# A change to a kernel

A Trainium2 kernel in Tile for eight cores. Each change is traced through the code before it is run; then its result is given, and at the end why.

## The inputs

From the reference program:

~~~python
kernel_name = 'mk_prb_d1_jaxref_r8_d39e0a'
~~~

The reference program's inputs, by name, type and shape, before any split over the cores:

~~~text
L0_attn_x: bfloat16 [4, 1024, 128]
L0_attn_w_qkv: bfloat16 [384, 128]
L0_attn_w_proj: bfloat16 [128, 128]
L0_attn_b_proj: bfloat16 [128]
L0_attn_rpe_q_table: bfloat16 [16, 8, 63]
L0_attn_rpe_k_table: bfloat16 [16, 8, 63]
L0_attn_rpe_v_table: bfloat16 [16, 63, 8]
L0_ffn_gate_w: bfloat16 [64, 128]
L0_ffn_gate_b: bfloat16 [64]
L0_ffn_w1: bfloat16 [64, 88, 128]
L0_ffn_w2: bfloat16 [64, 128, 88]
L0_ffn_w3: bfloat16 [64, 88, 128]
L0_ffn_ws1: bfloat16 [176, 128]
L0_ffn_ws2: bfloat16 [128, 176]
L0_ffn_ws3: bfloat16 [176, 128]
~~~

## The kernel

This version passes the check below. Parts that the changes do not touch are left out, as marked.

~~~python
import numpy as np
import concourse.bass as bass
import concourse.tile as tile
from concourse import mybir
BF = mybir.dt.bfloat16
F32 = mybir.dt.float32
I32 = mybir.dt.int32
U32 = mybir.dt.uint32
ACTF = mybir.ActivationFunctionType
ALU = mybir.AluOpType
AX = mybir.AxisListType
SCALE = 8 ** -0.5
EPS = 1e-5
GROUPS = [list(range(8))]
LOW, HIGH = 1e-28, 1e34
FULL = 2304
SAFE = 70.0 ** 2 / 3.0
def input_shard_spec():
    eight = ("core_a", "core_b", "hbm")
    return {
        "L0_ffn_w1": (eight, None, None),
        "L0_ffn_w2": (eight, None, None),
        "L0_ffn_w3": (eight, None, None),
    }
def units_of_bank(b):
    if b == 0:
        return [(J, J, 1, 128 * J, 0) for J in range(4)]
    if b == 1:
        return [(J, J - 1, 1, 128 * (J - 1), 0) for J in range(1, 5)]
    if b == 2:
        return [(0, 1, 1, 0, 1), (1, 2, 1, 128, 1), (2, 3, 1, 256, 1), (0, 3, 1, 384, 1)]
    if b == 3:
        return [(0, 2, 1, 0, 1), (1, 3, 1, 128, 1), (2, 0, 1, 256, 0), (3, 1, 1, 384, 0)]
    if b == 4:
        return [(3, 0, 1, 0, 0), (4, 0, 3, 128, 0)]
    return [(b, 0, 4, 0, 0)]
VIDX = {(0, J): J for J in range(8)}
VIDX.update({(1, J): 8 + J for J in range(3)})
def kernel(tc, ins, outs):
    nc = tc.nc
    V, S, G, T, Y = nc.vector, nc.scalar, nc.gpsimd, nc.tensor, nc.sync
# ... lines 42 to 45 left out
    def mm(o, l, r, start=False):
        T.matmul(o, lhsT=l, rhs=r, start=start, stop=True, skip_group_check=True)
    def view(t, offset, dims):
        a = t[:]
        return bass.AP(a.tensor, offset, [list(a.ap[0])] + [list(d) for d in dims])
    def flat(t):
        return t[:].rearrange("p a b -> p (a b)")
    with (
        tc.sbuf_pool(name="const", bufs=1) as C,
# ... lines 55 to 59 left out
        tc.tile_pool(name="dram", bufs=1, space=bass.MemoryType.DRAM) as D,
    ):
        def banks(*shapes):
            t = PS.tile([128, 2, 512], F32, name="bk", tag="s", bufs=3)
            res = []
            for k_, shape in enumerate(shapes):
                a = t[:shape[0], k_, 0:int(np.prod(shape[1:]))]
                res.append(a.rearrange("p (a b) -> p a b", a=shape[1]) if len(shape) == 3 else a)
            return res
        def bank(shape=(128, 512)):
            return banks(shape)[0]
        def single(name):
            return PM.tile([128, 512], F32, name=name, tag="m")
        xt = C.tile([128, 8, 128], BF, name="xt")
        Y.dma_start(out=xt[:, 0:4], in_=x[bass.ds(pid * 512, 512), :].rearrange("(p t) c -> p t c", t=4))
        S.dma_start(out=xt[:, 4:8], in_=x[bass.ds((pid // 2) * 1024 + (1 - half) * 512, 512), :].rearrange("(p t) c -> p t c", t=4))
        wqkv = C.tile([128, 3, 128], BF, name="wqkv")
        Y.dma_start(out=wqkv[:], in_=ins["L0_attn_w_qkv"][:, :].rearrange("(a p) c -> p a c", p=128))
        rk_in = C.tile([128, 63], BF, name="rk_in")
        S.dma_start(out=rk_in[:], in_=ins["L0_attn_rpe_k_table"][:, :, :].rearrange("h d m -> (h d) m"))
        rq_in = C.tile([128, 63], BF, name="rq_in")
        Y.dma_start(out=rq_in[:], in_=ins["L0_attn_rpe_q_table"][:, :, :].rearrange("h d m -> (h d) m"))
        rv_ap = ins["L0_attn_rpe_v_table"][:, :, :]
        rvn = C.tile([128, 2, 128], BF, name="rvn")
        for j in range(2):
            S.dma_start(out=rvn[:, j].rearrange("p (h d) -> p h d", d=8), in_=rv_ap[:, 62 * j, :][None].to_broadcast([128, 16, 8]))
        rv_in = C.tile([16, 63, 8], BF, name="rv_in")
        Y.dma_start(out=rv_in[:], in_=rv_ap)
        gw_in = C.tile([64, 128], BF, name="gw_in")
        Y.dma_start(out=gw_in[:], in_=ins["L0_ffn_gate_w"][:, :])
        gb = C.tile([128, 64], BF, name="gb")
        Y.dma_start(out=gb[:], in_=ins["L0_ffn_gate_b"][None, :].to_broadcast([128, 64]))
        wp_in = C.tile([128, 128], BF, name="wp_in")
        bp_in = C.tile([1, 128], BF, name="bp_in")
        ws1_in = C.tile([88, 2, 128], BF, name="ws1_in")
        ws3_in = C.tile([88, 2, 128], BF, name="ws3_in")
        ws2_in = C.tile([128, 176], BF, name="ws2_in")
        w1_in = C.tile([88, 8, 128], BF, name="w1_in")
        w3_in = C.tile([88, 8, 128], BF, name="w3_in")
        w2_in = C.tile([128, 8, 88], BF, name="w2_in")
        def late_loads():
            Y.dma_start(out=wp_in[:], in_=ins["L0_attn_w_proj"][:, :])
            Y.dma_start(out=bp_in[:], in_=ins["L0_attn_b_proj"][None, :])
            Y.dma_start(out=ws1_in[:], in_=ins["L0_ffn_ws1"][:, :].rearrange("(a p) c -> p a c", p=88))
            Y.dma_start(out=ws3_in[:], in_=ins["L0_ffn_ws3"][:, :].rearrange("(a p) c -> p a c", p=88))
            Y.dma_start(out=ws2_in[:], in_=ins["L0_ffn_ws2"][:, :])
            Y.dma_start(out=w1_in[:], in_=ins["L0_ffn_w1"][:, :, :].rearrange("e i c -> i e c"))
            Y.dma_start(out=w3_in[:], in_=ins["L0_ffn_w3"][:, :, :].rearrange("e i c -> i e c"))
            Y.dma_start(out=w2_in[:], in_=ins["L0_ffn_w2"][:, :, :].rearrange("e d i -> d e i"))
        def iota(shape, pattern, base, cm, name, dt=F32):
            t_ = C.tile(shape, dt, name=name)
            G.iota(t_[:], pattern, base=base, channel_multiplier=cm, allow_small_or_imprecise_dtypes=True)
            return t_
        def zero(t, eng=None):
            a = t[:]
            if len(a.shape) == 3:
                a = a.rearrange("p a b -> p (a b)")
            elif len(a.shape) == 4:
                a = a.rearrange("p a b c -> p (a b c)")
            (eng or G).memset(a.bitcast(U32), 0)
        warm = C.tile([128, 512], BF, name="warm")
        G.memset(warm[:].bitcast(U32), 0)
        def dummies(n):
            pw = single("pw")
            for _ in range(n):
                mm(pw[:], warm[:, 0:128], warm[:], start=True)
        iopi = iota([128, 1], [[0, 1]], 0, 1, "iopi", I32)
        iop = iota([128, 1], [[0, 1]], 0, 1, "iop")
        iof = iota([128, 128], [[1, 128]], 0, 0, "iof")
        odd_tab = iota([128, 8], [[0, 4], [1, 2]], 0, 0, "odd_tab")
        pid_tab = iota([128, 8], [[1, 8]], 0, 0, "pid_tab")
        rtab = C.tile([128, 5, 32], F32, name="rtab")
# ... lines 132 to 138 left out
        vvs = C.tile([128, 11, 16, 32], BF, name="vv")
        ones2 = float(np.array([0x3F803F80], np.uint32).view(np.float32)[0])
        G.memset(vvs[:, 4:8].rearrange("p a b c -> p (a b c)").bitcast(F32), ones2)
        io16 = C.tile([128, 512], BF, name="io16", tag="sN")
        G.iota(io16[:], [[0, 32], [1, 16]], base=0, channel_multiplier=0, allow_small_or_imprecise_dtypes=True)
        tq_p = C.tile([128, 320], BF, name="tq_p")
        tk_p = C.tile([128, 288], BF, name="tk_p")
        zero(tq_p)
        zero(tk_p)
        G.memset(vvs[:, 0:4].rearrange("p a b c -> p (a b c)").bitcast(F32), ones2)
        G.memset(vvs[:, 8:11].rearrange("p a b c -> p (a b c)").bitcast(F32), ones2)
        kds = [C.tile([128, 4, 34, 32], BF, name=f"kd{i}") for i in range(2)]
        qds = [C.tile([128, 4, 512], BF, name=f"qd{i}") for i in range(2)]
        zero(kds[0])
        pv = PB.tile([16, 320, 8], BF, name="pv", tag="big", bufs=1)
        G.memset(pv[:].rearrange("h u d -> h (u d)").bitcast(U32), 0)
        bts = [C.tile([128, 16, 32], BF, name=f"bt{i}") for i in range(2)]
        kA, qA, tqs, tks, tvs, E = {}, {}, {}, {}, {}, {}
        arr, wA = {}, {}
        ORDERED = {mybir.EngineType.PE, mybir.EngineType.DVE, mybir.EngineType.Activation, mybir.EngineType.SP, mybir.EngineType.Pool}
        with tc.manual_schedule(engines=ORDERED):
            for nm in ("k", "q"):
                arr[nm] = C.tile([128, 16, 32], BF, name="arr_" + nm, tag={"k": "sG", "q": "sH"}[nm])
                zero(arr[nm], V)
            onesr = C.tile([1, 128], BF, name="onesr")
            V.memset(onesr[:], 1.0)
            ones128 = C.tile([128, 1], BF, name="ones128")
            V.memset(ones128[:], 1.0)
            bad = C.tile([128, 4, 16], BF, name="bad")
            odd = C.tile([128, 2], F32, name="odd")
            V.tensor_copy(odd[:, 0:1], odd_tab[:, bass.ds(pid, 1)])
            natp = C.tile([128, 1], F32, name="natp")
# ... lines 171 to 174 left out
            pint = C.tile([128, 4], I32, name="pint")
            for j, (op_, val) in enumerate(((ALU.bitwise_and, 31), (ALU.arith_shift_right, 3), (ALU.bitwise_and, 7), (ALU.bitwise_and, 63))):
                V.tensor_scalar(pint[:, j:j + 1], iopi[:], val, None, op0=op_)
            perm = C.tile([128, 128], BF, name="perm")
            V.tensor_scalar(perm[:], iof[:], natp[:], None, op0=ALU.is_equal)
            pf = C.tile([128, 4], F32, name="pf")
            V.tensor_copy(pf[:], pint[:])
            r31, pdiv8, pmod8, pmod64 = (pf[:, j:j + 1] for j in range(4))
            ident = C.tile([128, 128], BF, name="ident")
            V.tensor_scalar(ident[:], iof[:], iop[:], None, op0=ALU.is_equal)
            hm = C.tile([128, 16], F32, name="hm")
            V.tensor_scalar(hm[:], iof[:, :16], pdiv8, None, op0=ALU.is_equal)
            V.tensor_scalar(arr["k"][:, :, 0:8], iof[:].rearrange("p (h d) -> p h d", d=8), iop[:], None, op0=ALU.is_equal)
            def rsqrt(va, n, name, fill=(), steps=3):
                fill = list(fill)
                def other():
                    if fill:
                        fill.pop(0)()
                yi = C.tile([128, n], I32, name=name + "_yi")
                V.tensor_scalar(yi[:], va.bitcast(I32), 1, None, op0=ALU.logical_shift_right)
                other()
                y = C.tile([128, n], F32, name=name + "_y")
                V.tensor_scalar(y[:].bitcast(I32), yi[:], -1, 0x5F3759DF, op0=ALU.mult, op1=ALU.add)
                other()
                for k_ in range(steps):
                    y = newton(y, va, n, f"{name}{k_}", other)
                while fill:
                    other()
                return y
            def newton(y, va, n, name, other=lambda: None):
                t_ = C.tile([128, n], F32, name=name + "_t")
                V.scalar_tensor_tensor(t_[:], y[:], -0.5, y[:], op0=ALU.mult, op1=ALU.mult)
                other()
                V.tensor_tensor(t_[:], t_[:], va, op=ALU.mult)
                other()
                y2 = C.tile([128, n], F32, name=name + "_y")
                V.scalar_tensor_tensor(y2[:], t_[:], 1.5, y[:], op0=ALU.add, op1=ALU.mult)
                other()
                return y2
            def norm(src, n, name, fill=(), steps=3):
                st = C.tile([128, n, 6], F32, name=name + "_st")
                mv = C.tile([128, n, 2], F32, name=name + "_mv")
                for t in range(n):
                    V.bn_stats(st[:, t], src[t])
                for t in range(n):
                    V.bn_aggr(mv[:, t], st[:, t])
                va = C.tile([128, n], F32, name=name + "_va")
                V.tensor_scalar(va[:], mv[:, :, 1], EPS, None, op0=ALU.add)
                return mv, va, rsqrt(va[:], n, name, fill, steps)
            rk = C.tile([128, 63], F32, name="rk")
            rq = C.tile([128, 63], F32, name="rq")
            blend = {}
            def eff1(nm, src):
                blend[nm] = C.tile([128, 63], F32, name=nm + "_t")
                V.tensor_scalar(blend[nm][:], src[:], is_even, None, op0=ALU.mult)
            def eff2(nm, src, dst):
                V.scalar_tensor_tensor(dst[:], src[:, ::-1], is_odd, blend[nm][:], op0=ALU.mult, op1=ALU.add)
            def arow(nm, row, tab, m):
                V.tensor_scalar(arr[nm][:, :, row], hm[:], tab[:, m:m + 1], SCALE, op0=ALU.mult, op1=ALU.mult)
            oh32 = C.tile([128, 32], F32, name="oh32")
            rtmp = C.tile([128, 5, 32], F32, name="rtmp")
            rowi = C.tile([128, 5], F32, name="rowi")
            fill = [
                lambda: V.tensor_scalar(arr["q"][:, :, 0:8], iof[:].rearrange("p (h d) -> p h d", d=8), iop[:], SCALE, op0=ALU.is_equal, op1=ALU.mult),
                lambda: eff1("rq", rq_in), lambda: eff1("rk", rk_in), lambda: eff2("rq", rq_in, rq), lambda: eff2("rk", rk_in, rk),
                lambda: arow("k", 8, rq, 0), lambda: arow("k", 9, rq, 62), lambda: arow("q", 10, rk, 62), lambda: arow("q", 11, rk, 0),
# ... lines 241 to 244 left out
            kon, qm0, qc0, qm1, qc1 = (rowi[:, j:j + 1] for j in range(5))
            dummies(9)
            wT = C.tile([128, 3, 128], BF, name="wT")
            pT = bank((128, 4, 128))
            for i in range(3):
                mm(pT[:, i], wqkv[:, i], ident[:], start=(i == 0))
            S.copy(wT[:], pT[:, 0:3])
            dummies(12)
            mv, va, rs = norm([xt[:, t] for t in range(8)], 8, "ln", fill, 2)
            nmr = C.tile([128, 8], F32, name="nmr")
            V.scalar_tensor_tensor(nmr[:], mv[:, :, 0], -1.0, rs[:], op0=ALU.mult, op1=ALU.mult)
            xnb = C.tile([128, 1024], BF, name="xnb", tag="sA")
            for t in (4, 5, 6):
                S.activation(xnb[:, t * 128:t * 128 + 128], xt[:, t], ACTF.Identity, scale=rs[:, t:t + 1], bias=nmr[:, t:t + 1])
            for t in (7, 0, 1, 2, 3):
                V.tensor_scalar(xnb[:, t * 128:t * 128 + 128], xt[:, t], mv[:, t, 0:1], rs[:, t:t + 1], op0=ALU.subtract, op1=ALU.mult)
            pA = bank((128, 2, 128))
            for j, (nm, i) in enumerate((("k", 1), ("q", 0))):
                mm(pA[:, j], wqkv[:, i], flat(arr[nm])[:, 0:128], start=(j == 0))
            wA0 = C.tile([128, 2, 128], BF, name="wA0")
            S.copy(wA0[:], pA[:])
            def wslice(nm, g):
                return wA0[:, {"k": 0, "q": 1}[nm]] if g == 0 else wA[nm][:, g * 128 - 128:g * 128]
            def weights_qk():
                ps = banks((128, 384), (128, 384))
                for p_, (nm, i) in zip(ps, (("k", 1), ("q", 0))):
                    mm(p_, wqkv[:, i], flat(arr[nm])[:, 128:512], start=True)
                for p_, nm in zip(ps, ("k", "q")):
                    wA[nm] = C.tile([128, 384], BF, name="wA_" + nm)
                    S.copy(wA[nm][:], p_)
            xnT = C.tile([128, 1024], BF, name="xnT")
            dummies(2)
            for hf in (1, 0):
                pt_ = bank((128, 4, 128))
                for t in range(4):
                    slot = (half * (3 - 2 * t) + (t + 4 * hf)) * 128
                    mm(pt_[:, t], xnb[:, bass.ds(slot, 128)], perm[:], start=(t == 0))
                (S.copy if hf else V.tensor_copy)(xnT[:, hf * 512:hf * 512 + 512].rearrange("p (q t) -> p q t", t=4), pt_.rearrange("p t q -> p q t"))
            def project(g, hf):
                if hf:
                    kA[g] = PB.tile([128, 1024], BF, name="kA", bufs=2)
                    qA[g] = PB.tile([128, 2, 512], BF, name="qA", bufs=2)
                    pk, pq = (bank(), single("pq")[:]) if g == 0 else banks((128, 512), (128, 512))
                else:
                    pk = bank()
                mm(pk, wslice("k", g), xnT[:, hf * 512:hf * 512 + 512], start=True)
                if hf:
                    mm(pq, wslice("q", g), xnT[:, 0:512], start=True)
                S.activation(kA[g][:, hf * 512:hf * 512 + 512], pk, ACTF.Identity, bias=kon)
                if hf:
                    V.tensor_scalar(qA[g][:, 0], pq, qm0, qc0, op0=ALU.mult, op1=ALU.add)
                    V.tensor_scalar(qA[g][:, 1, 128:512], pq[:, 128:512], qm1, qc1, op0=ALU.mult, op1=ALU.add)
        k8_d = D.tile([8, 16, 544], BF, name="k8_d")
        q8_d = D.tile([8, 16, 512], BF, name="q8_d")
        k8 = C.tile([128, 544], BF, name="k8", tag="sD")
        q8 = C.tile([128, 512], BF, name="q8", tag="sE")
        tq_d = D.tile([8, 16, 320], BF, name="tq_d")
        tk_d = D.tile([8, 16, 288], BF, name="tk_d")
        mask16 = C.tile([128, 512], BF, name="mask16")
        sel = C.tile([128, 32], BF, name="sel")
        def near_k():
            pa, pb = banks((128, 512), (128, 32))
            mm(pa, wT[:, 1], xnT[:, 0:512], start=True)
            mm(pb, wT[:, 1], xnT[:, 512:544], start=True)
            V.tensor_copy(k8[:, 0:512], pa)
            V.tensor_copy(k8[:, 512:544], pb)
            Y.dma_start(out=k8_d[:].rearrange("d h n -> h d n"), in_=k8[:, 0:544])
        def near_q():
            p_ = bank()
            mm(p_[:], wT[:, 0], xnT[:, 0:512], start=True)
            V.tensor_scalar(q8[:], p_[:], SCALE, None, op0=ALU.mult)
            Y.dma_start(out=q8_d[:].rearrange("d h n -> h d n"), in_=q8[:])
        with tc.manual_schedule(engines=ORDERED):
            dummies(2)
# ... lines 319 to 321 left out
            rs = newton(rs, va[:], 8, "ln2")
            for t in range(4):
                E["xn32", t] = C.tile([128, 128], F32, name=f"xn32_{t}", tag=f"sx{t}")
                G.tensor_scalar(E["xn32", t][:], xt[:, t], mv[:, t, 0:1], rs[:, t:t + 1], op0=ALU.subtract, op1=ALU.mult)
        def near_tables():
            V.tensor_scalar(tk_p[:, 127:188], rq[:, 1:62], rq[:, 0:1], SCALE, op0=ALU.subtract, op1=ALU.mult)
# ... lines 328 to 334 left out
            l15 = C.tile([128, 1], F32, name="l15")
# ... lines 336 to 338 left out
        def expand(g, masks=True):
            krep = PB.tile([128, 4, 544], BF, name="krep", bufs=1)
            qrep = PB.tile([128, 4, 512], BF, name="qrep", bufs=1)
            tqs[g] = PB.tile([128, 4, 320], BF, name="tqx", bufs=2)
            tks[g] = PB.tile([128, 4, 288], BF, name="tkx", bufs=2)
            for dst, d_, n, step in ((krep, k8_d, 544, 0), (qrep, q8_d, 512, 0), (tks[g], tk_d, 288, 1), (tqs[g], tq_d, 320, 1)):
                a = d_[:]
                m = 4 * n - 16 * step
                src = bass.AP(a.tensor, a.offset + 4 * g * n, [[step, 16], [16 * n, 8], [1, m]])
                Y.dma_start(out=flat(dst)[:, 0:m], in_=src)
            E["krep", g], E["qrep", g] = krep, qrep
        def mask_k(g):
            kd, krep = kds[g % 2], E["krep", g]
            V.tensor_tensor(kd[:, :, :, 0:16], krep[:].rearrange("p h (b l) -> p h b l", l=16), mask16[:, 0:16].unsqueeze(1).unsqueeze(1).to_broadcast([128, 4, 34, 16]), op=ALU.mult)
        def mask_q(g):
            qd, qrep = qds[g % 2], E["qrep", g]
            V.tensor_tensor(qd[:], qrep[:], mask16[:].unsqueeze(1).to_broadcast([128, 4, 512]), op=ALU.mult)
        rvt = C.tile([128, 2, 128], F32, name="rvt", tag="sI")
        rvrow = C.tile([128, 2, 128], F32, name="rvrow", tag="sJ")
        def value_rows():
            V.tensor_scalar(rvt[:], rvn[:, ::-1], is_even, None, op0=ALU.mult)
            V.scalar_tensor_tensor(rvrow[:], rvn[:], is_odd, rvt[:], op0=ALU.mult, op1=ALU.add)
        def values(side, J0, n):
            p_ = single("pvr")[:].rearrange("p (a b) -> p a b", a=4)
            for k_ in range(n):
                J = J0 + k_
                mm(p_[:, k_], xnT[:, J * 128:J * 128 + 128], wT[:, 2], start=(k_ == 0))
            i = VIDX[(side, J0)]
            V.tensor_tensor(vvs[:, i:i + n, :, 0:8], p_[:, 0:n].rearrange("p n (h d) -> p n h d", d=8), rvrow[:, side].rearrange("p (h d) -> p h d", d=8).unsqueeze(1).to_broadcast([128, n, 16, 8]), op=ALU.add)
        pv_d = D.tile([16, 320, 8], BF, name="pv_d")
        def value_tables():
            rv_t = C.tile([16, 63, 8], F32, name="rv_t", tag="sL")
            V.tensor_scalar(rv_t[:], rv_in[:], is_even[:16], None, op0=ALU.mult)
            rv = C.tile([16, 63, 8], F32, name="rv", tag="sM")
            V.scalar_tensor_tensor(rv[:], rv_in[:, ::-1, :], is_odd[:16], rv_t[:], op0=ALU.mult, op1=ALU.add)
            G.tensor_tensor(pv[:, 97:158], rv[:, 1:62], rv[:, 62:63].to_broadcast([16, 61, 8]), op=ALU.subtract)
            G.tensor_tensor(pv[:, 0:97], rv[:, 0:1].to_broadcast([16, 97, 8]), rv[:, 62:63].to_broadcast([16, 97, 8]), op=ALU.subtract)
            G.tensor_tensor(pv[:, 287:317], rv[:, 1:31], rv[:, 0:1].to_broadcast([16, 30, 8]), op=ALU.subtract)
            Y.dma_start(out=pv_d[:], in_=pv[:])
            for i in range(2):
                zero(bts[i])
            zero(kds[1])
        def load_tv(g):
            a = pv_d[:]
            tvs[g] = PB.tile([128, 4, 190, 8], BF, name="tvx", bufs=2)
            src = bass.AP(a.tensor, a.offset + 4 * g * 320 * 8, [[8, 128], [320 * 8, 4], [1, 190 * 8]])
            Y.dma_start(out=tvs[g][:].rearrange("p h u d -> p h (u d)"), in_=src)
        pidf = C.tile([128, 1], F32, name="pidf")
        ident32 = C.tile([128, 128], F32, name="ident32")
        upper = C.tile([128, 128], BF, name="upper")
        asel = C.tile([128, 4, 128], BF, name="asel")
        def late_constants():
            V.tensor_copy(pidf[:], pid_tab[:, bass.ds(pid, 1)])
            V.tensor_scalar(ident32[:], iof[:], iop[:], None, op0=ALU.is_equal)
            V.tensor_scalar(upper[:], iof[:], iop[:], None, op0=ALU.is_ge)
        def proj_constants():
            zero(asel, V)
            V.tensor_scalar(asel[:].rearrange("p g (h r) -> p (g h) r", r=32)[:, :, 0:8], iof[:].rearrange("p (h d) -> p h d", d=8), iop[:], None, op0=ALU.is_equal)
        def token_numbers():
            E["u32t"] = u32t = C.tile([128, 32], F32, name="u32t")
            G.tensor_scalar(u32t[:], iof[:, :32], r31, None, op0=ALU.is_ge)
            E["slot_e"] = iota([128, 2, 128], [[2, 2], [1, 2], [0, 64]], 0, 0, "slot_e")
            E["e_of"] = iota([128, 4], [[2, 4]], 0, 0, "e_of")
            E["iob"] = iob = C.tile([128, 512], BF, name="iob", tag="sN")
            G.iota(iob[:], [[1, 512]], base=-256, channel_multiplier=0, allow_small_or_imprecise_dtypes=True)
        wpP = C.tile([128, 4, 128], BF, name="wpP")
        oT = [C.tile([128, 2, 512], BF, name=f"oT{g}") for g in range(4)]
        def scores(items, ps):
            uns = [units_of_bank(b) for b, h in items]
            for n in range(4):
                for k_, (b, h) in enumerate(items):
                    if n < len(uns[k_]):
                        J, it, nit, col, side = uns[k_][n]
                        g, r = h // 4, 32 * (h % 4)
                        mm(ps[k_][:, col:col + 128 * nit], kA[g][r:r + 32, J * 128:J * 128 + 128], qA[g][r:r + 32, side, it * 128:(it + nit) * 128], start=(n == 0))
        def op(grp, n, o, l, r, start=False):
            return (grp, max(n, 60), lambda: mm(o, l, r, start=start))
# ... lines 416 to 423 left out
            def kb(grp, col, n, jb, sec, c):
                if full:
                    return
                blk = view(kd, (hh * 34 + jb) * 32 + 16 * sec, [[1, 32]])
                ops.append(op(grp, n, ps[32 * grp:32 * grp + 32, col:col + n], blk, tk[:, hh, c:c + n]))
            def qb(cb, c, t0, nt):
                if full:
                    mm(p4[:, 0:nt, 16 * cb:16 * cb + 16], tq[:, hh, c:c + 128], qh[:, t0:t0 + nt, cb, :])
# ... lines 432 to 451 left out
        def value_ops(b, h, pr, av, started):
            ops = []
            r = 32 * (h % 4)
            for J, it, nit, col, side in units_of_bank(b):
                ops.append(op(h % 4, 128 * nit, av[r:r + 32, it * 128:(it + nit) * 128], vvs[:, VIDX[(side, J)], h, :], pr[:, col:col + 128 * nit], start=(h not in started)))
                started.add(h)
            return ops
        def table_ops(h, P, te):
            t4 = te[:].rearrange("p (t c) -> p t c", c=128)
            P0, P1, P2 = (p_.rearrange("p (j c) -> p j c", c=128) for p_ in P)
            def part(cb, lo, t0, nt, src, first=False):
                l = tvs[h // 4][:, h % 4, lo:lo + 16, :].rearrange("p u d -> p (u d)")
                mm(t4[:, t0:t0 + nt, 16 * cb:16 * cb + 16], l, src[:, 0:nt, 16 * cb:16 * cb + 16], start=first)
            for cb in range(8):
                part(cb, 112 - 16 * cb, 0, 4, P0, cb == 0)
            for cb in (6, 7):
                part(cb, 240 - 16 * cb, 0, 4, P1)
            for cb in (0, 1):
                part(cb, 174 - 16 * cb, 1, 3, P2)
# ... lines 471 to 483 left out
        flag = C.tile([1, 1], F32, name="flag")
        flagi = C.tile([1, 1], I32, name="flagi")
        def finish_group(g, av, check):
            at = W.tile([128, 512], F32, name="at", bufs=1)
            V.transpose(at[:], av[:])
            a3 = at[:].rearrange("p (n r) -> p n r", r=32)
            rec = W.tile([128, 16], F32, name="rec", bufs=2)
            V.reciprocal(rec[:], a3[:, :, 8])
            if check:
                inside = W.tile([128, 16], F32, name="inside", bufs=2)
# ... lines 494 to 504 left out
        def attend(groups, orders, hooks):
# ... lines 506 to 511 left out
            while len(done_groups) < len(groups) or step <= max(hooks, default=0):
# ... lines 513 to 515 left out
                if quad:
                    pair = [PS.tile([128, 2, 512], F32, name="s", tag="s", bufs=3) for _ in range(2)]
                    scores(quad, [pair[k_ // 2][:, k_ % 2] for k_ in range(4)])
                    cols += 512
                    prs = [PB.tile([128, 2, 512], BF, name="pr", bufs=13) for _ in range(2)]
# ... lines 521 to 534 left out
                while ready and count < 8:
                    b, h = ready[0]
                    g = h // 4
                    if g not in avs:
                        if any(k_ not in done_groups for k_ in avs):
                            break
                        avs[g] = PAV.tile([128, 512], F32, name="av")
# ... lines 542 to 566 left out
                for h, te in masks:
                    tm = W.tile([128, 512], BF, name="tm", bufs=3)
# ... lines 569 to 580 left out
        FAR = [(b, hh) for b in (5, 6, 7, 4, 3) for hh in range(4)]
        FAR += [(0, 0), (0, 1), (1, 0), (0, 2), (1, 1), (2, 0), (0, 3), (1, 2), (2, 1), (1, 3), (2, 2), (2, 3)]
        STAG = [[0, 1, 2, 5, 6, 7, 3, 4], [5, 0, 1, 2, 6, 7, 3, 4], [5, 6, 7, 0, 1, 2, 3, 4], [5, 6, 7, 3, 0, 1, 2, 4]]
        MIX = [(STAG[hh][k_], hh) for k_ in range(8) for hh in range(4)]
        STAG3 = [[0, 1, 2, 5, 6, 7, 3, 4], [5, 0, 1, 2, 6, 7, 3, 4], [5, 6, 0, 1, 2, 7, 3, 4], [5, 6, 7, 0, 1, 2, 3, 4]]
        LAST = [(STAG3[hh][k_], hh) for k_ in range(8) for hh in range(4)]
        orders = [FAR, MIX, MIX, LAST]
        gx = C.tile([128, 512], F32, name="gx", tag="sF")
        gxb = C.tile([128, 512], BF, name="gxb", tag="sK")
        gwT = C.tile([128, 64], F32, name="gwT")
        cum_d = D.tile([8, 8, 512], BF, name="cum_d")
        def softmax64(pl, n, name):
            mx = C.tile([128, n], F32, name=name + "_mx")
            V.tensor_reduce(mx[:], pl, axis=AX.X, op=ALU.max)
            sc = C.tile([128, n, 64], F32, name=name + "_sc", tag="sI")
            V.tensor_tensor(sc[:], pl, mx[:].unsqueeze(2).to_broadcast([128, n, 64]), op=ALU.subtract)
            return sc
        def softmax64b(sc, n, name):
            S.activation(sc[:], sc[:], ACTF.Exp)
            sm = C.tile([128, n], F32, name=name + "_sm")
            V.tensor_reduce(sm[:], sc[:], axis=AX.X, op=ALU.add)
            V.reciprocal(sm[:], sm[:])
            return sm
        def gate1b():
            p_, pg = banks((128, 64), (128, 4, 128))
            mm(p_, gw_in[:], ident[:64, :64], start=True)
            for t in range(4):
                mm(pg[:, t], E["xn32", t][:], ident32[:], start=(t == 0))
            V.tensor_copy(gwT[:], p_)
            V.tensor_copy(gx[:].rearrange("p (q t) -> p q t", t=4), pg[:].rearrange("p t q -> p q t"))
            G.tensor_copy(gxb[:], gx[:])
            E["gwTb"] = C.tile([128, 64], BF, name="gwTb")
            G.tensor_copy(E["gwTb"][:], gwT[:])
        def gate2a():
            pl = single("pl")[:, 0:256].rearrange("p (a b) -> p a b", a=4)
            for t in range(4):
                mm(pl[:, t], gx[:, t * 128:t * 128 + 128], gwT[:], start=(t == 0))
            E["gate"] = softmax64(pl, 4, "gate")
        def gate2c():
            sc = E["gate"]
            sm = softmax64b(sc, 4, "gate")
            mt = C.tile([128, 4, 64], F32, name="mt")
            top = C.tile([128, 4, 8], F32, name="top")
            msel = C.tile([128, 4, 64], BF, name="msel")
            V.tensor_tensor(mt[:], sc[:], sm[:].unsqueeze(2).to_broadcast([128, 4, 64]), op=ALU.mult)
            V.tensor_tensor(mt[:], mt[:], gb[:].unsqueeze(1).to_broadcast([128, 4, 64]), op=ALU.add)
            for t in range(4):
                V.max(top[:, t], mt[:, t])
            V.tensor_tensor(msel[:], mt[:], top[:, :, 5:6].to_broadcast([128, 4, 64]), op=ALU.is_ge)
            E["msel"] = msel
        def gate2b():
            msel = E["msel"]
            pc = single("pc")[:64]
            for t in range(4):
                mm(pc[:, t * 128:t * 128 + 128], msel[:, t], upper[:], start=(t == 0))
            cum = C.tile([64, 512], BF, name="cum", tag="sE")
            V.tensor_copy(cum[:], pc)
            with tc.collective(replica_groups=GROUPS, shared_outs=[cum_d[:]], sems=1) as cc:
                (recv,) = cc.sems
                cc.remote_dma_broadcast_einops(cum_d[:], cum[:], remote_sem=recv, rearrange="R (S e) f -> S e R f")
                cc.wait_inc(recv, 16, acquire=[cum_d[:]])
        w1T = C.tile([128, 8, 88], BF, name="w1T")
        w3T = C.tile([128, 8, 88], BF, name="w3T")
        s1T = C.tile([128, 2, 88], BF, name="s1T")
        s3T = C.tile([128, 2, 88], BF, name="s3T")
        s2T = C.tile([88, 2, 128], BF, name="s2T")
        def weights_up(src, dst):
            ps = banks((128, 4, 88), (128, 4, 88))
            for j in range(2):
                for e in range(4):
                    mm(ps[j][:, e], src[:, 4 * j + e], ident[:88, :88], start=(e == 0))
            for j in range(2):
                S.copy(dst[:, 4 * j:4 * j + 4], ps[j])
        def weights_down():
            E["w2T"] = C.tile([88, 8, 128], BF, name="w2T", tag="sA")
            ps = banks((88, 4, 128), (88, 4, 128))
            for j in range(2):
                for e in range(4):
                    mm(ps[j][:, e], w2_in[:, 4 * j + e], ident[:], start=(e == 0))
            for j in range(2):
                S.copy(E["w2T"][:, 4 * j:4 * j + 4], ps[j])
        def weights_shared():
            pu, pd = banks((128, 4, 88), (88, 2, 128))
            for a in range(2):
                mm(pu[:, a], ws1_in[:, a], ident[:88, :88], start=(a == 0))
                mm(pu[:, 2 + a], ws3_in[:, a], ident[:88, :88])
                mm(pd[:, a], ws2_in[:, a * 88:a * 88 + 88], ident[:], start=(a == 0))
            S.copy(s1T[:], pu[:, 0:2])
            S.copy(s3T[:], pu[:, 2:4])
            S.copy(s2T[:], pd)
        def weights_out():
            wpT = C.tile([128, 128], BF, name="wpT")
            p_ = bank((128, 4, 128))
            mm(p_[:, 0], wp_in[:], ident[:], start=True)
            S.copy(wpT[:], p_[:, 0])
            E["wpT"] = wpT
        def weights_out2():
            wpT = E["wpT"]
            p_ = bank((128, 4, 128))
            for g in range(4):
                mm(p_[:, g], asel[:, g], wpT[:], start=(g == 0))
            S.copy(wpP[:], p_[:])
        def swiglu(p1, p3, dst):
            th = W.tile([88, 512], F32, name="th", bufs=1)
            S.activation(th[:], p1, ACTF.Tanh, scale=0.5)
            V.scalar_tensor_tensor(th[:], th[:], 1.0, p1, op0=ALU.add, op1=ALU.mult)
            V.scalar_tensor_tensor(dst, th[:], 0.5, p3, op0=ALU.mult, op1=ALU.mult)
        hs = {}
        def shared_up(a):
            hs[a] = C.tile([88, 512], BF, name=f"hs{a}", tag=("sG", "sH")[a])
            p1, p3 = banks((88, 512), (88, 512))
            mm(p1, s1T[:, a], gxb[:], start=True)
            mm(p3, s3T[:, a], gxb[:], start=True)
            swiglu(p1, p3, hs[a][:])
        def shared_down():
            E["acc"] = acc = C.tile([128, 4, 128], F32, name="acc", tag="sF")
            pz = bank((128, 4, 128))
            for t in range(4):
                mm(pz[:, t], onesr[:], bp_in[:], start=(t == 0))
                for a in range(2):
                    mm(pz[:, t], hs[a][:, t::4], s2T[:, a])
            V.tensor_tensor(acc[:], pz[:], xt[:, 0:4], op=ALU.add)
        def slots1():
            crows = cum_d[:].rearrange("e r (k f) -> (e r k) f", f=128)
            E["crows"] = crows
            cr = C.tile([128, 2, 128], BF, name="cr")
            G.dma_start(out=cr[:], in_=crows.rearrange("(a p) f -> p a f", p=128))
            ei = C.tile([128, 2], I32, name="ei")
            V.tensor_scalar(ei[:, 0:1], iopi[:], 5, None, op0=ALU.arith_shift_right)
            V.tensor_scalar(ei[:, 1:2], iopi[:], 6, None, op0=ALU.arith_shift_right)
            ef = C.tile([128, 2], F32, name="ef")
            V.tensor_copy(ef[:], ei[:])
            u32t, slot_e, e_of = (E[k_] for k_ in ("u32t", "slot_e", "e_of"))
            esel = C.tile([128, 2, 128], BF, name="esel")
# ... lines 715 to 717 left out
        def slots2a():
            E["cw"] = cw = C.tile([128, 2, 32], BF, name="cw")
            for a in range(2):
                V.tensor_scalar(cw[:, a], E["u32t"][:], E["cr"][:, a, 127:128], None, op0=ALU.mult)
        def slots2():
            cw, esel, e_of, crows = (E[k_] for k_ in ("cw", "esel", "e_of", "crows"))
            pre = bank((128, 4, 32))
            for k_ in range(4):
                mm(pre[:, k_], esel[:, k_ % 2], cw[:, k_ // 2], start=(k_ == 0))
            full_t = C.tile([128, 4, 32], F32, name="full_t")
            V.tensor_scalar(full_t[:], pre[:], pmod64, None, op0=ALU.is_le)
            ntile = C.tile([128, 4], F32, name="ntile")
            V.tensor_reduce(ntile[:], full_t[:], axis=AX.X, op=ALU.add)
            V.tensor_tensor(full_t[:], full_t[:], pre[:], op=ALU.mult)
            rank = C.tile([128, 4], F32, name="rank")
            V.tensor_reduce(rank[:], full_t[:], axis=AX.X, op=ALU.max)
            V.tensor_scalar(rank[:], rank[:], -1.0, pmod64, op0=ALU.mult, op1=ALU.add)
            rowf = C.tile([128, 4], F32, name="rowf")
            V.tensor_scalar(rowf[:], ntile[:], 31.0, None, op0=ALU.min)
            V.scalar_tensor_tensor(rowf[:], e_of[:], 32.0, rowf[:], op0=ALU.mult, op1=ALU.add)
            rowu = C.tile([128, 4], U32, name="rowu")
            V.tensor_copy(rowu[:], rowf[:])
            gr = C.tile([128, 4, 128], BF, name="gr", tag="sM")
# ... lines 741 to 743 left out
        def slots3():
            ntile, rank, gr = E["ntile"], E["rank"], E["gr"]
            tin_f = C.tile([128, 4], F32, name="tin_f")
            junk = C.tile([128, 128], BF, name="junk")
            for k_ in range(4):
                V.tensor_scalar(junk[:], gr[:, k_], rank[:, k_:k_ + 1], 0.0, op0=ALU.is_le, op1=ALU.add, accum_out=tin_f[:, k_:k_ + 1])
            tok = C.tile([128, 4], F32, name="tok")
            V.scalar_tensor_tensor(tok[:], ntile[:], 128.0, tin_f[:], op0=ALU.mult, op1=ALU.add)
            toku = C.tile([128, 4], U32, name="toku")
            tokc = C.tile([128, 4], F32, name="tokc")
            V.tensor_scalar(tokc[:], tok[:], 4095.0, None, op0=ALU.min)
            V.tensor_copy(toku[:], tokc[:])
            xe = C.tile([128, 4, 128], BF, name="xe", tag="sL")
            for k_ in range(4):
                G.indirect_dma_start(out=xe[:, k_], out_offset=None, in_=x, in_offset=bass.IndirectOffsetOnAxis(ap=toku[:, k_:k_ + 1], axis=0))
            E.update(tin_f=tin_f, xe=xe)
        E["ally"] = ally = PB.tile([128, 8, 528], BF, name="ally", tag="big", bufs=1)
        def expert1a():
            xe = E["xe"]
            emv, _, ers = norm([xe[:, k_] for k_ in range(4)], 4, "eln")
            E["xn"] = [C.tile([128, 128], BF, name=f"xne{k_}", tag=f"sx{k_}") for k_ in range(4)]
            for k_ in range(4):
                V.tensor_scalar(E["xn"][k_][:], xe[:, k_], emv[:, k_, 0:1], ers[:, k_:k_ + 1], op0=ALU.subtract, op1=ALU.mult)
        def expert1b():
            xeT = C.tile([128, 512], BF, name="xeT")
            pe = bank((128, 4, 128))
            for k_ in range(4):
                mm(pe[:, k_], E["xn"][k_][:], ident[:], start=(k_ == 0))
            S.copy(xeT[:], flat(pe))
            E["xeT"] = xeT
        def expert2():
            xeT = E["xeT"]
            gwTb = E["gwTb"]
            pl2 = bank((128, 4, 64))
            for k_ in range(4):
                mm(pl2[:, k_], xeT[:, k_ * 128:k_ * 128 + 128], gwTb[:], start=(k_ == 0))
            E["eg"] = softmax64(pl2[:], 4, "eg")
        def expert2b():
            sc2, e_of = E["eg"], E["e_of"]
            sm2 = softmax64b(sc2, 4, "eg")
            eg = C.tile([128, 4], F32, name="eg")
            V.scalar_tensor_tensor(eg[:], pidf[:].to_broadcast([128, 4]), 8.0, e_of[:], op0=ALU.mult, op1=ALU.add)
            wsl = C.tile([128, 4], F32, name="wsl")
            for k_ in range(4):
                oh = W.tile([128, 64], F32, name="oh")
                V.scalar_tensor_tensor(oh[:], iof[:, :64], eg[:, k_:k_ + 1], sc2[:, k_], op0=ALU.is_equal, op1=ALU.mult)
                V.tensor_reduce(wsl[:, k_:k_ + 1], oh[:], axis=AX.X, op=ALU.add)
            V.tensor_tensor(wsl[:], wsl[:], sm2[:], op=ALU.mult)
            E["wsl"] = wsl
        def expert3():
            xeT = E["xeT"]
            E["he"] = C.tile([88, 512], BF, name="he", tag="sC")
            ps = banks((88, 512), (88, 512))
            for p_, w_ in zip(ps, (w1T, w3T)):
                for e in range(8):
                    mm(p_[:, 64 * e:64 * e + 64], w_[:, e], xeT[:, 64 * e:64 * e + 64], start=(e == 0))
            swiglu(ps[0], ps[1], E["he"][:])
        def expert4():
            he, wsl = E["he"][:], E["wsl"]
            py = bank((128, 4, 128))
            for e in range(8):
                r = 64 * (e % 2)
                mm(py[r:r + 64, e // 2], he[:, 64 * e:64 * e + 64], E["w2T"][:, e], start=(e < 2))
            pay = C.tile([128, 4, 132], BF, name="pay")
            zero(pay)
            for k_ in range(4):
                V.tensor_scalar(pay[:, k_, 0:128], py[:, k_], wsl[:, k_:k_ + 1], None, op0=ALU.mult)
            V.tensor_copy(pay[:, :, 128], E["ntile"][:])
            V.tensor_copy(pay[:, :, 129], E["tin_f"][:])
            with tc.collective(replica_groups=GROUPS, shared_outs=[ally[:]], sems=1) as cc:
                (recv,) = cc.sems
                cc.remote_dma_broadcast_einops(ally[:], flat(pay), remote_sem=recv, repeat="R p f -> S p R f")
                cc.wait_inc(recv, 16, acquire=[ally[:]])
        al4 = ally[:].rearrange("p r (k f) -> p (r k) f", f=132)
        def combine1():
            rel = C.tile([128, 32], F32, name="rel")
            V.scalar_tensor_tensor(rel[:], al4[:, :, 128], 128.0, al4[:, :, 129], op0=ALU.mult, op1=ALU.add)
            offs = C.tile([128, 1], F32, name="offs")
            V.tensor_scalar(offs[:], pidf[:], -512.0, -256.0, op0=ALU.mult, op1=ALU.add)
            V.tensor_scalar(rel[:], rel[:], offs[:], None, op0=ALU.add)
            E["rel"] = rel
            E["pm"] = single("pm")
        ohs = {}
        def combine2(s0, s1):
            for s_ in sorted(ohs):
                mm(E["pm"][:], al4[:, s_, 0:128], ohs.pop(s_)[:], start=(s_ == 0))
            for s_ in range(s0, s1):
                ohs[s_] = W.tile([128, 512], BF, name="ohs", bufs=5)
                (G if s_ % 5 == 4 else V).tensor_scalar(ohs[s_][:], E["iob"][:], E["rel"][:, s_:s_ + 1], None, op0=ALU.is_equal)
        def combine3():
            E["yT"] = C.tile([128, 512], BF, name="yT", tag="sK")
            V.tensor_copy(E["yT"][:], E["pm"][:])
        lo = half * 512
        def project_out(po, gs, first):
            for g in gs:
                of = oT[g][:].rearrange("p a n -> p (a n)")
                for t in range(4):
                    mm(po[:, t], of[:, bass.ds(lo + t, 128, step=4)], wpP[:, g], start=(first and g == gs[0] and t == 0))
        def early_out():
            if "base" not in E:
                E["base"] = C.tile([128, 4, 128], F32, name="base", tag="sD")
            base = E["base"]
            po = bank((128, 4, 128))
            for t in range(4):
                mm(po[:, t], E["yT"][:, t::4], ident[:], start=(t == 0))
            project_out(po, (0, 1, 2), False)
            V.tensor_tensor(base[:], E["acc"][:], po[:], op=ALU.add)
# ... lines 851 to 887 left out
        def row_max(g):
            pmx = single("pmx")
            for hh in range(4):
# ... lines 891 to 905 left out
                rm = W.tile([128, 4], F32, name="rm", bufs=2)
# ... lines 907 to 912 left out
        fin = C.tile([128, 512], BF, name="fin")
        def last_out():
            po = bank((128, 4, 128))
            project_out(po, (3,), True)
            V.tensor_tensor(fin[:], flat(E["base"]), flat(po), op=ALU.add)
        with tc.manual_schedule(engines=ORDERED):
            last_out()
            some_bad = nc.values_load(flagi[:1, 0:1], min_val=0, max_val=8192)
            with tc.If(some_bad > 0, preferred_fallthrough_block=False):
                mx = PB.tile([128, 512], F32, name="mx", tag="big", bufs=1)
                nmt = C.tile([128, 4, 32], BF, name="nmt", tag="sG")
# ... lines 924 to 935 left out
        every = PB.tile([128, 8, 512], BF, name="every", tag="big", bufs=1)
# ... lines 937 to 944 left out
~~~

## The check

Each version is built for the chip and then run in the instruction-level simulator with its race detector on. The run must end, and the outputs must be finite and agree with the reference within bounds. A version can fail by a data race, a semaphore race, a deadlock, NaN or inf, wrong values, a read of memory that it has not written, or a refusal by the build. The simulator fills memory that was never written with NaN and refuses most reads of bytes that still belong to an earlier tile. Tile gives a tile its slot at its first write; tiles of one tag take their slots in the order in which the code first writes them, while other ready work may be reordered; a deadlock over slots is found when the kernel is built. The race detector takes semaphore waits and drains, with what follows from them, as order. Queue order serves between TensorE's matmuls and transposes, except in the row-tile case below; on another engine it does not order a compute instruction's write after an earlier compute instruction's read, whatever the distance. It also counts as data races, when nothing orders them, two engines on one PSUM bank and 32-partition quadrant, reads included; two matmuls from different row tiles of one tiling mode into one bank and quadrant; and two Pool instructions in which different Q7 cores both read or both write the same 16 partitions, the cores being counted from each operand's start partition. A wait on an engine's compute instruction covers its earlier compute instructions. Most reads of SBUF or PSUM bytes last written under another tensor's name are refused, padding included.

## Change 1, to the kernel above

~~~diff
--- before.py
+++ after.py
@@ -149,9 +149,7 @@
         G.memset(vvs[:, 8:11].rearrange("p a b c -> p (a b c)").bitcast(F32), ones2)
         kds = [C.tile([128, 4, 34, 32], BF, name=f"kd{i}") for i in range(2)]
         qds = [C.tile([128, 4, 512], BF, name=f"qd{i}") for i in range(2)]
-        zero(kds[0])
         pv = PB.tile([16, 320, 8], BF, name="pv", tag="big", bufs=1)
-        G.memset(pv[:].rearrange("h u d -> h (u d)").bitcast(U32), 0)
         bts = [C.tile([128, 16, 32], BF, name=f"bt{i}") for i in range(2)]
         kA, qA, tqs, tks, tvs, E = {}, {}, {}, {}, {}, {}
         arr, wA = {}, {}
@@ -185,42 +183,16 @@
             hm = C.tile([128, 16], F32, name="hm")
             V.tensor_scalar(hm[:], iof[:, :16], pdiv8, None, op0=ALU.is_equal)
             V.tensor_scalar(arr["k"][:, :, 0:8], iof[:].rearrange("p (h d) -> p h d", d=8), iop[:], None, op0=ALU.is_equal)
-            def rsqrt(va, n, name, fill=(), steps=3):
-                fill = list(fill)
-                def other():
-                    if fill:
-                        fill.pop(0)()
-                yi = C.tile([128, n], I32, name=name + "_yi")
-                V.tensor_scalar(yi[:], va.bitcast(I32), 1, None, op0=ALU.logical_shift_right)
-                other()
-                y = C.tile([128, n], F32, name=name + "_y")
-                V.tensor_scalar(y[:].bitcast(I32), yi[:], -1, 0x5F3759DF, op0=ALU.mult, op1=ALU.add)
-                other()
-                for k_ in range(steps):
-                    y = newton(y, va, n, f"{name}{k_}", other)
-                while fill:
-                    other()
-                return y
-            def newton(y, va, n, name, other=lambda: None):
-                t_ = C.tile([128, n], F32, name=name + "_t")
-                V.scalar_tensor_tensor(t_[:], y[:], -0.5, y[:], op0=ALU.mult, op1=ALU.mult)
-                other()
-                V.tensor_tensor(t_[:], t_[:], va, op=ALU.mult)
-                other()
-                y2 = C.tile([128, n], F32, name=name + "_y")
-                V.scalar_tensor_tensor(y2[:], t_[:], 1.5, y[:], op0=ALU.add, op1=ALU.mult)
-                other()
-                return y2
-            def norm(src, n, name, fill=(), steps=3):
+            def norm(src, n, name):
                 st = C.tile([128, n, 6], F32, name=name + "_st")
                 mv = C.tile([128, n, 2], F32, name=name + "_mv")
                 for t in range(n):
                     V.bn_stats(st[:, t], src[t])
                 for t in range(n):
                     V.bn_aggr(mv[:, t], st[:, t])
-                va = C.tile([128, n], F32, name=name + "_va")
-                V.tensor_scalar(va[:], mv[:, :, 1], EPS, None, op0=ALU.add)
-                return mv, va, rsqrt(va[:], n, name, fill, steps)
+                rs = C.tile([128, n], F32, name=name + "_rs")
+                G.tensor_scalar(rs[:], mv[:, :, 1], EPS, -0.5, op0=ALU.add, op1=ALU.pow)
+                return mv, rs
             rk = C.tile([128, 63], F32, name="rk")
             rq = C.tile([128, 63], F32, name="rq")
             blend = {}
@@ -250,7 +222,7 @@
                 mm(pT[:, i], wqkv[:, i], ident[:], start=(i == 0))
             S.copy(wT[:], pT[:, 0:3])
             dummies(12)
-            mv, va, rs = norm([xt[:, t] for t in range(8)], 8, "ln", fill, 2)
+            mv, rs = norm([xt[:, t] for t in range(8)], 8, "ln")
             nmr = C.tile([128, 8], F32, name="nmr")
             V.scalar_tensor_tensor(nmr[:], mv[:, :, 0], -1.0, rs[:], op0=ALU.mult, op1=ALU.mult)
             xnb = C.tile([128, 1024], BF, name="xnb", tag="sA")
@@ -258,11 +230,8 @@
                 S.activation(xnb[:, t * 128:t * 128 + 128], xt[:, t], ACTF.Identity, scale=rs[:, t:t + 1], bias=nmr[:, t:t + 1])
             for t in (7, 0, 1, 2, 3):
                 V.tensor_scalar(xnb[:, t * 128:t * 128 + 128], xt[:, t], mv[:, t, 0:1], rs[:, t:t + 1], op0=ALU.subtract, op1=ALU.mult)
-            pA = bank((128, 2, 128))
-            for j, (nm, i) in enumerate((("k", 1), ("q", 0))):
-                mm(pA[:, j], wqkv[:, i], flat(arr[nm])[:, 0:128], start=(j == 0))
-            wA0 = C.tile([128, 2, 128], BF, name="wA0")
-            S.copy(wA0[:], pA[:])
+            for f in fill:
+                f()
             def wslice(nm, g):
                 return wA0[:, {"k": 0, "q": 1}[nm]] if g == 0 else wA[nm][:, g * 128 - 128:g * 128]
             def weights_qk():
@@ -273,7 +242,6 @@
                     wA[nm] = C.tile([128, 384], BF, name="wA_" + nm)
                     S.copy(wA[nm][:], p_)
             xnT = C.tile([128, 1024], BF, name="xnT")
-            dummies(2)
             for hf in (1, 0):
                 pt_ = bank((128, 4, 128))
                 for t in range(4):
@@ -315,11 +283,17 @@
             V.tensor_scalar(q8[:], p_[:], SCALE, None, op0=ALU.mult)
             Y.dma_start(out=q8_d[:].rearrange("d h n -> h d n"), in_=q8[:])
         with tc.manual_schedule(engines=ORDERED):
-            dummies(2)
+            pA = bank((128, 2, 128))
+            for j, (nm, i) in enumerate((("k", 1), ("q", 0))):
+                mm(pA[:, j], wqkv[:, i], flat(arr[nm])[:, 0:128], start=(j == 0))
+            wA0 = C.tile([128, 2, 128], BF, name="wA0")
+            S.copy(wA0[:], pA[:])
+            dummies(1)
             project(0, 1)
             near_k()
             near_q()
-            rs = newton(rs, va[:], 8, "ln2")
+            zero(kds[0])
+            G.memset(pv[:].rearrange("h u d -> h (u d)").bitcast(U32), 0)
             for t in range(4):
                 E["xn32", t] = C.tile([128, 128], F32, name=f"xn32_{t}", tag=f"sx{t}")
                 G.tensor_scalar(E["xn32", t][:], xt[:, t], mv[:, t, 0:1], rs[:, t:t + 1], op0=ALU.subtract, op1=ALU.mult)
@@ -760,7 +734,7 @@
         E["ally"] = ally = PB.tile([128, 8, 528], BF, name="ally", tag="big", bufs=1)
         def expert1a():
             xe = E["xe"]
-            emv, _, ers = norm([xe[:, k_] for k_ in range(4)], 4, "eln")
+            emv, ers = norm([xe[:, k_] for k_ in range(4)], 4, "eln")
             E["xn"] = [C.tile([128, 128], BF, name=f"xne{k_}", tag=f"sx{k_}") for k_ in range(4)]
             for k_ in range(4):
                 V.tensor_scalar(E["xn"][k_][:], xe[:, k_], emv[:, k_, 0:1], ers[:, k_:k_ + 1], op0=ALU.subtract, op1=ALU.mult)
~~~

### Trace

**Step 1. Hunks in order.**
- Hunk 1 drops `zero(kds[0])` and the Pool memset of `pv` (pool PB, tag "big", bufs=1). The tile() calls stay.
- Hunk 2 deletes `rsqrt` and `newton`. `norm` now gets a [128, n] F32 `rs` from one Pool instruction, `G.tensor_scalar(... EPS, -0.5, op0=ALU.add, op1=ALU.pow)`, and returns two values.
- Hunk 3 changes the `norm` call for eight token tiles.
- Hunk 4 removes the `pA`/`wA0` block and runs `fill` in a plain loop after `xnb`.
- Hunk 5 drops `dummies(2)`.
- Hunk 6 puts the `pA` block at the head of the second manual block, with `dummies(1)`. It replaces the extra Newton step by the two memsets.
- Hunk 7 unpacks two values in `expert1a`.

**Step 2. Do the moved memsets still precede every reader?** The code writing `kds[0]` in the printed lines is `V.tensor_tensor(kd[:, :, :, 0:16], ...)` in `mask_k`. It writes columns 0:16 of 32, so columns 16:32 need the zero. `mask_k` is defined after the second manual block closes, so no call to it can stand before the memset there. The matmul readers, `view(kd, ...)`, are defined later still. Tile records the memset before those accesses and orders them with semaphores. The 4-D shape [128, 4, 34, 32] goes through the flattening branch of `zero`: 4352 BF elements, 2176 words, a whole number.

For `pv`, `value_tables` writes rows 97:158, 0:97 and 287:317 of 320, then `Y.dma_start(out=pv_d[:], in_=pv[:])` reads all of it. Rows 158:287 and 317:320 come only from the memset. `value_tables` is also defined after the block, so the memset is first. Both stay on Pool over the same partitions 0 to 15, which one Q7 core serves in both instructions; the cross-core case does not arise.

**Step 3. Tag "big", bufs=1.** The first writes run `pv`, then `ally`, then `mx` or `every`. Moving the first write of `pv` into the second block leaves it ahead of `ally`, whose first write is the collective in `expert4`. The order is intact, and the last printed reader of `pv` is the DMA to `pv_d`. No slot cycle follows.

**Step 4. Are the deleted names used elsewhere?** `rsqrt` was called by `norm` only, and `newton` by `rsqrt` and by `rs = newton(rs, va[:], 8, "ln2")`, which the diff removes. `va` was used there and in `norm`. The three lines left out at 319 to 321 appear in the diff's context as `project(0, 1)`, `near_k()`, `near_q()`; none uses them. Both printed `norm` calls are updated. Lines left out elsewhere (attend, finish_group, near_ops, near_tables, row_max, run_ops, slots1, slots2 and others) cannot be checked.

**Step 5. Is the new Pool instruction legal?** Its input `mv[:, :, 1]` is F32 in SBUF with a step of two elements; the output is F32 in SBUF. Pool is barred from PSUM, and neither operand is there. The two scalars are immediates. For n = 8 the shapes are [128, 8] against [128, 8]; for n = 4, [128, 4]. The Trainium skill does not say whether Pool's ALU has `pow`. The kernel already issues two-operation `G.tensor_scalar` with subtract and mult, so the form is taken, but the operation code itself stays an open risk.

Value: (var + 1e-5) to the power -0.5 is the rsqrt wanted. Variance is at least 0, so the base is positive and finite; a zero variance gives about 316. No NaN follows. The earlier path needed two or three Newton steps, and the later `xn32` used a third; one `pow` result now serves both. A result accurate to fp32 is at least as good for the gate's top-6 choice; how accurate Pool's `pow` is, the printed code does not tell.

**Step 6. Ordering around `rs`.** VectorE's `bn_aggr` writes `mv[:, 0]` to `mv[:, 7]`; Pool reads after, VectorE reads `rs` for `nmr`, and ScalarE reads `rs[:, t:t + 1]` as scale. All are traced tile accesses, so Tile places the waits. Can the in-order queues lock? Pool's queue ahead of `pow` holds iotas and memsets with no dependence on `norm`. VectorE waits at `nmr` for Pool, and Pool waits for `bn_aggr`, which is ahead of `nmr`. There is no cycle.
Pool's `xn32` then reads `rs` written by Pool: core k reads its own partitions 16k to 16k+15, all starting at partition 0. That rules out the cross-core case, and Tile's wait for the traced access closes the order.

**Step 7. The `fill` loop.** The old code popped entries in list order and drained the rest, so all ran once in that order. The new loop does the same, later in time. Who reads what they write? `arr["q"]` columns 0:8, the `blend` tiles, `rq`, `rk` and the `arow` rows. Before the loop the instructions between `norm` and it are `nmr` and `xnb`, which read `mv`, `rs`, `xt`, `nmr`. None depends on `fill`. The `pA` matmuls read `flat(arr[nm])[:, 0:128]`; that block would have been at issue if `pA` had stayed before the loop, but it now stands in the next manual block. The bias `kon` and the factor `qm0` are read first in `project`. The loop variable `f` shadows no printed closure's free name.

**Step 8. `wA0` and PSUM slots.** `wslice` closes over `wA0`, assigned in the same function scope. Its first call is in `project(0, 1)`, after `wA0 = C.tile(...)`. `weights_qk` does not need it.
Tag "s", bufs=3, now takes `pT`, `pt_` (hf=1), `pt_` (hf=0), `pA`, then `pk`. `pA` is the fourth and reuses `pT`'s slot, released by `S.copy(wT[:], ...)`, issued far earlier on ScalarE. `pk` takes the slot of the first `pt_`, released by `S.copy` into `xnT`, also ahead of `S.copy(wA0...)`. PE's next waits are all on earlier instructions. `pA[:, 0]` has start=True and `pA[:, 1]` uses disjoint columns 128:256 of the same bank, where the cleared bits make it overwrite; that is as the PSUM page allows.
Dropping dummies removes only `pw` writes that nothing reads.

**Step 9. Space.** The Newton tiles go, and `rs` of 32 and 16 bytes per partition arrives; the total shrinks. Names `ln_rs` and `eln_rs` are new and do not clash with printed names.

**Step 10. Weighing.** No fault was found in the printed lines. The riskiest new access is the Pool `pow` read of `mv[:, :, 1]` and the reads of `rs` by three engines; traced tile accesses close its order. What remains is whether Pool takes `pow` and how exact it is. The next risk is the full-tile read of `pv`, closed by the memset placed ahead of `value_tables`. The forecast is a pass, with a refusal by the build as the chief alternative.

Verdict before the run: it passes the check (chance of passing: 83 in 100).

### Result

The version was refused by the build.

~~~text
AssertionError: tensor_scalar on nc.gpsimd: op0=add and op1=pow must each be one of bypass, add, subtract, mult, max, min, is_equal, is_gt, is_ge, is_le, is_lt, the Pool engine's TENSOR_SCALAR op set (neuron-cc: NCC_IXCG966 "Instruction engine check failed (Pool)"; a bit-vector op pair is a Vector-engine-only form there, NCC_IBIR766). not_equal and the bit-vector ops run on nc.vector.tensor_scalar; divide, pow, mod and abs_max on neither engine's tensor_scalar
~~~

## Trying a fix

Step 5 of the trace left open whether Pool takes `pow`, and that is the fault: the message names `op0=add and op1=pow`, the pair with `EPS, -0.5` in `norm`. It also bars `pow` from `nc.vector.tensor_scalar`, so changing `G` to `V` would not help. A repair must supply (variance + EPS) to the power -0.5 from accepted operations. No other printed line uses `pow`.

~~~diff
--- before.py
+++ after.py
@@ -192,5 +192,14 @@
                     V.bn_aggr(mv[:, t], st[:, t])
                 rs = C.tile([128, n], F32, name=name + "_rs")
-                G.tensor_scalar(rs[:], mv[:, :, 1], EPS, -0.5, op0=ALU.add, op1=ALU.pow)
+                va = C.tile([128, n], F32, name=name + "_va")
+                V.tensor_scalar(va[:], mv[:, :, 1], EPS, None, op0=ALU.add)
+                yi = C.tile([128, n], I32, name=name + "_yi")
+                V.tensor_scalar(yi[:], va[:].bitcast(I32), 1, None, op0=ALU.logical_shift_right)
+                V.tensor_scalar(rs[:].bitcast(I32), yi[:], -1, 0x5F3759DF, op0=ALU.mult, op1=ALU.add)
+                t_ = C.tile([128, n], F32, name=name + "_t")
+                for _ in range(3):
+                    V.scalar_tensor_tensor(t_[:], rs[:], -0.5, rs[:], op0=ALU.mult, op1=ALU.mult)
+                    V.tensor_tensor(t_[:], t_[:], va[:], op=ALU.mult)
+                    V.scalar_tensor_tensor(rs[:], t_[:], 1.5, rs[:], op0=ALU.add, op1=ALU.mult)
                 return mv, rs
             rk = C.tile([128, 63], F32, name="rk")
~~~

Every new instruction has a form that the passing kernel already issued on VectorE, and three steps give `xnb` and `xn32` one refined `rs`, and the expert path its own. The four small tiles hold 128 bytes per partition for n = 8 and 64 for n = 4, less than the old Newton tiles. The in-place updates are elementwise and Tile orders them. The remaining risk is a fault in the moved `fill`, `pA` or memsets that the early refusal hid; a pass is likely. Chance of passing: 86 in 100.

The patched version passed the check.

The run confirms that the build takes the shift, multiply-add and Newton forms in `norm`, and that nothing else in the change fails the check; the patched version was not run on a chip. The patch cures the fault. It gives up the single Pool instruction: the arithmetic returns to VectorE, with three steps ahead of `xnb`.

## Why change 1 failed

The deciding rule comes from the message: each operation of a Pool `tensor_scalar` must be in that engine's set for this form, which the builder asserts. The line would be reached first from the `norm` call for the eight token tiles. Before the change, `rsqrt` and `newton` built the inverse square root on VectorE from a shift, multiplies and adds, so no instruction needed a power.

On a chip. The build refuses this version, so no program exists and nothing reaches a chip.

The trace in hindsight. Step 5 stopped at the right line and let it through. It argued "The kernel already issues two-operation `G.tensor_scalar` with subtract and mult, so the form is taken". That shows that two scalars with other operations are accepted; it says nothing of `pow`. The step did leave the operation code as "an open risk", and step 10 named a build refusal as the chief alternative, yet the forecast stayed at 83.

The printed code gave a hint only: the other printed Pool `tensor_scalar` calls use subtract, mult, is_ge and is_equal, and the deleted code did without a power.

The refusal left the rest of the change untested in the failing version. The patch leaves the moved memsets, the `fill` loop and the moved `pA` block untouched, and the patched version passed with them.

To carry over. When a change brings an ALU operation to an instruction form where the kernel has not used it, check that operation against that engine's set for that form: `tensor_scalar` refuses `pow` on Pool and on VectorE alike, however many other operation pairs it takes.
